# A change to a kernel

A Trainium2 kernel in raw Bass. Each change is traced through the code before it is run; then its result is given, and at the end why.

## The inputs

The reference program's inputs, by name, type and shape:

~~~text
x: float32 [16, 128, 128]
ctx_1024: float32 [16, 128, 128]
L0_xattn_Wq: float32 [128, 128]
L0_xattn_bq: float32 [128]
L0_xattn_Wk: float32 [128, 128]
L0_xattn_bk: float32 [128]
L0_xattn_Wv: float32 [128, 128]
L0_xattn_bv: float32 [128]
L0_xattn_Wo: float32 [128, 128]
L0_xattn_bo: float32 [128]
L0_ffn_Wr: float32 [128, 16]
L0_ffn_Wg: float32 [16, 128, 64]
L0_ffn_Wu: float32 [16, 128, 64]
L0_ffn_Wd: float32 [16, 64, 128]
L0_ffn_Sg: float32 [128, 128]
L0_ffn_Su: float32 [128, 128]
L0_ffn_Sd: float32 [128, 128]
~~~

## The kernel

This version passes the check below. Parts that the changes do not touch are left out, as marked.

~~~python
from contextlib import ExitStack
import numpy as np
import concourse.bass as bass
from concourse import mybir
F32 = mybir.dt.float32
F32R = mybir.dt.float32r
F16 = mybir.dt.float16
BF16 = mybir.dt.bfloat16
ALU = mybir.AluOpType
ACT = mybir.ActivationFunctionType
AX_X = mybir.AxisListType.X
P = 128
H, DH = 16, 8
HG = 4
NHG = H // HG
NB = 2
T = NB * P
E, FE = 16, 64
NCH = E * FE // P + 1
SHARED = NCH - 1
PAIRS = SHARED // 2
# ... lines 22 to 30 left out
def at_start(i):
    return isinstance(i, int) and i == 0
# ... lines 33 to 35 left out
def constants():
    i = np.arange(P)
    dist = ((BIAS_A + np.abs(i[:, None] - i[None, :])) / BIAS_SCALE).astype(np.float16)
    feature = np.arange(E * FE).reshape(SHARED, P)
    owner = np.arange(E).reshape(E // 2, 2).T.reshape(E)
    select = (owner[:, None, None] == feature[None] // FE).astype(np.float32)
    return {"c_ident": np.eye(P, dtype=np.float32), "c_dist": dist, "c_select": select}
def xattn_moe_kernel(nc, x, ctxT, wqkvoT, bqk, bv, bo, wgT, wuT, wd, wr, c_ident, c_dist, c_select, out):
    NG = x.shape[1] // NB
# ... lines 45 to 50 left out
    with stack:
# ... lines 52 to 55 left out
        def sem(name):
            return stack.enter_context(nc.semaphore(name))
        x_all = sb("x_all", [P, NG * NB, P])
        x1_all = sb("x1_all", [P, NG * NB, P])
        wT = sb("wT", [P, 4, P])
# ... lines 61 to 69 left out
        select = sb("select", [ER, SHARED, P])
# ... lines 71 to 73 left out
        bias_T = sb("bias_T", [P, 2, HG * P])
        neg_half, eps_sb = sb("neg_half", [P, NB]), sb("eps_sb", [P, NB])
        ctx_all = sb("ctx_all", [P, NG * T])
        ctx_g = sb("ctx_g", [P, T])
        stats1, mv1 = sb("stats1", [P, NB, 6]), sb("mv1", [P, NB, 2])
        ve1, rstd1 = sb("ve1", [P, NB]), sb("rstd1", [P, NB])
        xn, xnT = sb("xn", [P, NB, P]), sb("xnT", [P, T])
        qk_parts = sb("qk_parts", [P, 2, 2, T], F16)
        stacks_sb = sb("stacks_sb", [AROWS, 2, 2, H, T], F16)
# ... lines 83 to 96 left out
        x2_hi, x2_lo = sb("x2_hi", [P, T], F32R), sb("x2_lo", [P, T], F32R)
# ... lines 98 to 103 left out
        cwT = sb("cwT", [E, T])
        select_r, cwT_r = sb("select_r", [ER, SHARED, P], F32R), sb("cwT_r", [ER, T], F32R)
        cwT_hi = sb("cwT_hi", [ER, T], F32R)
        crep = sb("crep", [P, NCH - 1, T])
        th, tg = sb("th", [P, 2, T]), sb("tg", [P, 2, T])
        hid = sb("hid", [P, 2, NCH, T])
        zero, ones16 = sb("zero", [P, 1]), sb("ones16", [P, 1])
        carrier, pool_carrier = sb("carrier", [P, 1]), sb("pool_carrier", [P, 2])
        qk_dram = nc.dram_tensor("qk_dram", [2, 5, P, T], F16, kind="Internal").ap()
        cw_dram = nc.dram_tensor("cw_dram", [NG, E, T], F32, kind="Internal").ap()
        ps_s = [psum("ps_s0", [P, 512]), psum("ps_s1", [P, 512])]
# ... lines 115 to 118 left out
        ps_up = [psum("ps_up0", [P, 2, T]), psum("ps_up1", [P, 2, T])]
        ps_m = psum("ps_m", [P, 512])
        ps_nm = ps_pv[0:2 * H, T:T + P // 2].bitcast(F16)
        ps_qk, ps_v, ps_k0 = ps_st[1], ps_s[1][:, 0:T], ps_s[0][:, 0:T]
        ps_x2T, ps_lg, ps_cwT = ps_st[0][:, 0:T], ps_st[0][:, T:T + NB * E], ps_pv[0:E, 0:T]
        ps_xT = ps_st[0][:, T:2 * T]
        ps_bias = (ps_up[0][:].rearrange("p k t -> p (k t)"), ps_m[:])
        ps_dn, ps_aT, ps_o = ps_m[:, 0:T], ps_m[:, T:T + P], ps_m[:, T + P:2 * T]
        ps_spread = [bank[:, i * T:(i + 1) * T] for bank in (ps_s[0], ps_s[1], ps_st[1], ps_st[0]) for i in range(2)]
        s_x, s_wqkvo, s_small, s_ident, s_dist, s_wg, s_wu, s_wd, s_x_rest, s_ctx_rest = (
            sem(n) for n in ("s_x", "s_wqkvo", "s_small", "s_ident", "s_dist", "s_wg", "s_wu", "s_wd", "s_x_rest",
                             "s_ctx_rest"))
        s_ctx, s_qd, s_kd, s_stack, s_cwd, s_out = (sem(n) for n in ("s_ctx", "s_qd", "s_kd", "s_stack", "s_cwd", "s_out"))
        s_crep = [sem("s_crep0"), sem("s_crep1")]
        s_nm = [sem("s_nm0"), sem("s_nm1")]
        wd_half, dve_setup, act_setup = sem("wd_half"), sem("dve_setup"), sem("act_setup")
        xT_mm, q_mm, k_mm, v_mm, s_mm, nm_mm, st_mm, pv_mm, pvT_mm, aT_mm, o_mm, x2T_mm, lg_mm, cwT_mm, up_mm, dn_mm = (
            sem(n) for n in ("xT_mm", "q_mm", "k_mm", "v_mm", "s_mm", "nm_mm", "st_mm", "pv_mm", "pvT_mm", "aT_mm", "o_mm",
                             "x2T_mm", "lg_mm", "cwT_mm", "up_mm", "dn_mm"))
        xT_sb, qkhi_sb, nm_sb, exp_sb, pvev_sb, aT_sb, x2hi_sb, lexp_sb, cwT_sb, tanh_sb = (
            sem(n) for n in ("xT_sb", "qkhi_sb", "nm_sb", "exp_sb", "pvev_sb", "aT_sb", "x2hi_sb", "lexp_sb", "cwT_sb",
                             "tanh_sb"))
        st1_sb, mv1_sb, xn_sb, qklo_sb, v_sb, max_sb, nh_sb, ns_sb, rden_sb, attn_sb, x1_sb, st2_sb, mv2_sb, x2n_sb = (
            sem(n) for n in ("st1_sb", "mv1_sb", "xn_sb", "qklo_sb", "v_sb", "max_sb", "nh_sb", "ns_sb", "rden_sb",
                             "attn_sb", "x1_sb", "st2_sb", "mv2_sb", "x2n_sb"))
        x2lo_sb, lmax_sb, lsh_sb, route_sb, cw_sb, tg_sb, hid_sb, y_sb = (
            sem(n) for n in ("x2lo_sb", "lmax_sb", "lsh_sb", "route_sb", "cw_sb", "tg_sb", "hid_sb", "y_sb"))
        ve1_sb, rstd1_sb, xb_sb, ve2_sb, rstd2_sb, hc_sb, ctx_sb = (
            sem(n) for n in ("ve1_sb", "rstd1_sb", "xb_sb", "ve2_sb", "rstd2_sb", "hc_sb", "ctx_sb"))
        own = sem("pool_own")
# ... lines 149 to 155 stand in the diff
        ROUTE = 6
        def run_steps(eng, step):
            step(0, 1, 2, 3, 1)
            with eng.Fori(0, (NG - 4) // 2) as turn:
                for k in range(1, 3):
                    step(*(turn * 2 + (k + i) for i in range(4)), (k + 1) % 2)
            step(NG - 3, NG - 2, NG - 1, None, (NG - 2) % 2)
            step(NG - 2, NG - 1, None, None, (NG - 1) % 2)
        block = stack.enter_context(nc.Block())
        @block.sync
        def _(sp):
            def write_parts(p, buf):
                if not (at_start(p) or (isinstance(p, int) and p == 1)):
                    sp.wait_ge(st_mm, 2 * NHG * (p - 1))
# ... lines 170 to 176 left out
            def stack_k(p, buf):
                if at_start(p):
                    sp.wait_ge(act_pads, 1)
                elif isinstance(p, int) and p == 1:
                    sp.wait_ge(dve_pads, 2)
                sp.wait_ge(s_kd, 32 * p + 32)
                for plane, row in ((2, 0), (3, 2 * DH)):
                    src = bass.AP(qk_dram.tensor, (buf * 5 + plane) * (P * T), [[H * T, 2 * DH], [1, H * T]])
                    sp.dma_start(stacks_sb[row:row + 2 * DH, buf, 1].rearrange("r h t -> r (h t)"), src).then_inc(s_stack, 16)
            def stack_q(p, buf):
# ... lines 187 to 189 left out
                for row in (0, 2 * DH):
                    src = bass.AP(qk_dram.tensor, buf * 5 * (P * T), [[H * T, 2 * DH], [1, H * T]])
# ... lines 192 to 195 left out
            def spread_weights(f):
# ... lines 197 to 200 left out
                for part in range(2):
                    for odd in range(2):
                        src = bass.AP(cw_dram.tensor, f * (E * T) + (2 * odd + part) * (n * T), [[0, FE], [1, n * T]])
                        sp.dma_start(crep[FE * odd:FE * (odd + 1), n * part:n * part + n].rearrange("e c t -> e (c t)"),
                                     src).then_inc(s_crep[part], 16)
# ... lines 206 to 208 left out
            def load_more():
                sp.wait_ge(s_nm[0], 16)
                sp.wait_ge(s_nm[1], 16)
                sp.dma_start(ctx_all[:, 2 * T:4 * T], ctxT[:, 2 * T:4 * T]).then_inc(s_ctx, 16)
            def load_rest():
                sp.wait_ge(s_stack, 128)
                sp.dma_start(wd_sb[:], wd).then_inc(s_wd, 16)
                sp.dma_start(ctx_all[:, 4 * T:], ctxT[:, 4 * T:]).then_inc(s_ctx_rest, 16)
# ... lines 217 to 220 left out
            def step(f, a, p, q, abuf):
# ... lines 222 to 224 left out
                if p is not None: write_parts(p, 1 - abuf)
                if not at_start(a): shift_rows(a, 0, abuf)
                if p is not None: stack_k(p, 1 - abuf)
                if not at_start(a): shift_rows(a, 1, abuf)
                if p is not None: stack_q(p, 1 - abuf)
                if at_start(a): load_more()
                if f is not None:
                    spread_weights(f)
                if f is not None and not at_start(f):
# ... lines 234 to 236 left out
            sp.dma_start(wT[:], wqkvoT).then_inc(s_wqkvo, 16)
            sp.dma_start(bqk_sb[:], bqk).then_inc(s_wqkvo, 16)
            sp.dma_start(ctx_all[:, 0:2 * T], ctxT[:, 0:2 * T]).then_inc(s_ctx, 16)
# ... lines 240 to 250 left out
            store(NG - 2)
            store(NG - 1)
            sp.wait_ge(s_out, 16 * NG)
        @block.tensor
        def _(pe):
            mm = nc.tensor.matmul
            def keep_clock(n, bank=None):
                for _ in range(n):
                    nc.tensor.transpose(ps_up[1][:, 0, 0:P] if bank is None else bank, ident[:], ident[:])
            def project_x(p):
                pe.wait_ge(xn_sb, p + 1)
                for b in range(NB):
                    last = nc.tensor.transpose(ps_xT[:, b * P:(b + 1) * P], xn[:, b, :], ident[:])
                last.then_inc(xT_mm, 1)
            def project_q(p):
                pe.wait_ge(xT_sb, p + 1)
# ... lines 267 to 273 stand in the diff
                    pe.wait_ge(s_wqkvo, 32)
# ... lines 275 to 281 stand in the diff
                    pe.wait_ge(max_sb, 2 * NHG * p)
                if isinstance(p, int) and p == 2:
                    pe.wait_ge(s_ctx_rest, 16)
                for b in range(NB):
                    last = mm(ps_v[:, b * P:(b + 1) * P], ctx_g[:, b * P:(b + 1) * P], wT[:, 2, :], start=True, stop=True)
                last.then_inc(v_mm, 1)
            def scores(a, b, g, buf):
                bank, n = ps_s[g % 2], 2 * NHG * a + NHG * b + g
                if b == 0 and g == 0:
                    pe.wait_ge(s_stack, 64 * a + 64)
                    if at_start(a):
                        pe.wait_ge(s_dist, 16)
                        pe.wait_ge(act_setup, 1)
                        pe.wait_ge(own, 6)
                        pe.wait_ge(dve_pads, 1)
                        pe.wait_ge(act_pads, 1)
                    elif isinstance(a, int) and a == 1:
# ... lines 299 to 307 stand in the diff
                    last = mm(bank[:, o:o + P], qs[buf][0:ZROWS, h, b * P:(b + 1) * P],
                              ks[buf][0:ZROWS, h, b * P:(b + 1) * P],
                              start=(g > 0), stop=True, skip_group_check=True)
                last.then_inc(s_mm, 1)
            def shift_T(a, b):
                pe.wait_ge(ns_sb, 2 * a + b + 1)
                if b == 1:
                    pe.wait_ge(nm_sb, 2 * a + 1)
                nc.tensor.transpose(ps_nm, nsplit[:, b, :, :].rearrange("p s h -> p (s h)"), ident16[:]).then_inc(nm_mm, 1)
            def bias(bank, g):
                h0, first, last = HG * g, True, None
                n_split = min(max(SPLIT_SLOPES - h0, 0), HG)
                n_small = min(max(SPLIT_SLOPES + SMALL_SLOPES - h0, 0), HG) - n_split
                if n_split:
                    for part in (slope_hi, slope_lo):
                        last = mm(bank[:, 0:n_split * P], dist16[:], part[:, h0:h0 + n_split, :], start=first, stop=False,
                                  skip_group_check=True)
                        first = False
                if n_small:
                    j = h0 + n_split - SPLIT_SLOPES
                    last = mm(bank[:, n_split * P:(n_split + n_small) * P], dist16[:], slope_small[:, j:j + n_small, :],
                              start=first, stop=False, skip_group_check=True)
# ... lines 330 to 337 left out
            def scores_T(a, b, g, buf, f=None):
                bank, n = scores_bank(a, g), 2 * NHG * a + NHG * b + g
                seeded = not at_start(a) and (b, g) in ((0, 0), (1, 0), (1, 1))
                if f is not None:
# ... lines 342 to 344 left out
                if seeded and b == 0:
                    pe.wait_ge(seed0_sb, a)
                elif seeded:
                    pe.wait_ge(seed1_sb, 2 * a + g - 1)
                elif not (at_start(a) and b == 0 and g < 2):
# ... lines 350 to 356 left out
                for h in range(HG * g, HG * g + HG):
                    o = (h - HG * g) * P
                    last = mm(bank[:, o:o + P], ks[buf][:, h, b * P:(b + 1) * P], qs[buf][:, h, b * P:(b + 1) * P],
                              start=first, stop=True, skip_group_check=True)
                    first = False
                last.then_inc(st_mm, 1)
            def weigh_values(a, b, f=None):
                pe.wait_ge(exp_sb, 2 * NHG * a + NHG * (b + 1))
# ... lines 365 to 367 left out
                if f is not None:
# ... lines 369 to 371 left out
                for r in range(2):
                    n = (3, 1)[r]
                    for c in range(4):
                        h = 4 * c + 3 * r
                        last = mm(ps_pv[32 * c:32 * c + 32, r * 3 * P:(r * 3 + n) * P], v_aug[:, b, r, c, :],
                                  probs[:, b, h * P:(h + n) * P], start=True, stop=True, skip_group_check=True)
# ... lines 378 to 383 left out
            def attention_T(a, b, f):
                if at_start(a) and b == 0:
                    pe.wait_ge(bias_sb, 2)
# ... lines 387 to 389 left out
                if f is not None and not at_start(f):
                    pe.wait_ge(y_sb, f)
                nc.tensor.transpose(ps_aT, attn[:], ident[:]).then_inc(aT_mm, 1)
            def project_out(a, b):
                pe.wait_ge(aT_sb, 2 * a + b + 1)
                mm(ps_o, attnT[:], wT[:, 3, :], start=True, stop=True).then_inc(o_mm, 1)
# ... lines 396 to 400 left out
            def router(f):
                for b in range(NB):
                    for n, (u, w) in enumerate(((x2_lo, wr_hi), (x2_hi, wr_lo), (x2_hi, wr_hi))):
                        last = mm(ps_lg[:, b * E:(b + 1) * E], u[:, b * P:(b + 1) * P], w[:], start=(n == 0), stop=(n == 2))
                last.then_inc(lg_mm, 1)
            def weights_T(f, a):
                pe.wait_ge(cw_sb, f + 1)
                if a is not None:
# ... lines 409 to 412 left out
            def weights_T_twice(f):
                pe.wait_ge(cw_sb, f + 1)
                for row in (0, 32):
                    for b in range(NB):
                        last = mm(ps_pv[row:row + E, b * P:(b + 1) * P], cw[:, b, :], ident[:], start=True, stop=True,
                                  skip_group_check=True)
                last.then_inc(cwT_mm, 1)
            def up(f, c):
# ... lines 421 to 428 left out
                for k, weights in enumerate(gate_up):
                    for n, w in enumerate(weights):
                        mm(ps_up[c % 2][:, k, :], w[:, c, :], x2_hi[:], start=(k == 0 and n == 0), stop=False,
                           skip_group_check=True)
                if c == 0:
                    pe.wait_ge(x2lo_sb, f + 1)
                for k, (hi, _) in enumerate(gate_up):
                    last = mm(ps_up[c % 2][:, k, :], hi[:, c, :], x2_lo[:], start=False, stop=True, skip_group_check=True)
                last.then_inc(up_mm, 1)
            def down(f, chunks, buf, out_product=None, weighted_sb=None, by_dve=0):
                for c in chunks:
                    if c == 0:
                        if at_start(f):
                            pe.wait_ge(wd_half, 1)
                        elif out_product is None:
                            pe.wait_ge(y_sb, f)
                        if out_product is not None:
                            pe.wait_ge(x1_sb, 2 * out_product + 2)
                    if c == SHARED:
# ... lines 448 to 457 stand in the diff
                    last.then_inc(dn_mm, 1)
            def first():
                scores(0, 0, 0, 0)
                scores(0, 0, 1, 0)
                keep_clock(1)
                project_q(1)
                project_k(1)
# ... lines 465 to 485 left out
                values_T(0, 0)
                scores_T(0, 1, 2, 0)
                scores_T(0, 1, 3, 0)
                attention_T(0, 0, None)
                weigh_values(0, 1)
                project_out(0, 0)
                project_v(1)
# ... lines 493 to 513 stand in the diff
                scores(a, 1, 1, abuf)
# ... lines 515 to 529 stand in the diff
            def second_half(f, a, p, q, abuf):
                up(f, 4)
                scores_T(a, 0, 2, abuf)
                weights_T(f, a)
                scores_T(a, 0, 3, abuf)
                up(f, 5)
                if not at_start(f): down(f - 1, (8,), abuf)
                scores_T(a, 1, 0, abuf)
                weigh_values(a, 0, f)
                scores_T(a, 1, 1, abuf)
                scores_T(a, 1, 2, abuf)
                values_T(a, 0)
                up(f, 6)
                scores_T(a, 1, 3, abuf)
                attention_T(a, 0, f)
                up(f, 7)
                weigh_values(a, 1)
                project_out(a, 0)
                if p is not None: project_v(p)
                values_T(a, 1)
# ... lines 550 to 556 stand in the diff
            project_x(0)
            keep_clock(3)
            project_q(0)
            keep_clock(5)
            project_v(0)
            keep_clock(5)
            project_x(1)
            keep_clock(24)
            bias_tiles()
            keep_clock(2)
            first()
            run_steps(pe, step)
            f, last = NG - 1, (NG - 1) % 2
            def spread(*chunks):
# ... lines 571 to 590 stand in the diff
            pe.wait_ge(cwT_sb, f + 2)
            pe.wait_ge(cwTlo_sb, 1)
            pe.wait_ge(select_sb, 1)
            spread(0, 1)
            up(f, 6)
            down(f - 1, (8,), 1 - last)
            spread(2, 3)
            up(f, 7)
# ... lines 599 to 601 left out
            down(f, range(NCH), last, weighted_sb=hw_sb)
        @block.scalar
        def _(act):
            fn = nc.scalar.activation
            def x_T(p):
                act.wait_ge(xT_mm, p + 1)
                fn(xnT[:], ps_xT, ACT.Copy).then_inc(xT_sb, 1)
            def qk_first():
                act.wait_ge(s_wqkvo, 32)
                act.wait_ge(k_mm, 1)
                fn(qk_parts[:, 1, 0, :], ps_k0, ACT.Identity, bias=bqk_sb[:, 1:2]).then_inc(qkhi_sb, 1)
                x_T(0)
                act.wait_ge(dve_setup, 2)
                act.wait_ge(q_mm, 1)
                fn(qk_parts[:, 0, 0, :], ps_qk[:, 0:T], ACT.Identity, bias=bqk_sb[:, 0:1]).then_inc(qkhi_sb, 1)
            def qk_high(p, k):
                if k:
                    act.wait_ge(k_mm, p + 1)
                    act.wait_ge(s_kd, 32 * p)
                else:
                    act.wait_ge(q_mm, p + 1)
                    act.wait_ge(s_qd, 16 * p)
                fn(qk_parts[:, k, 0, :], ps_qk[:, k * T:(k + 1) * T], ACT.Identity, bias=bqk_sb[:, k:k + 1]).then_inc(qkhi_sb, 1)
            def shift_copy(a, b):
# ... lines 626 to 628 left out
                fn(nmT[:, b, :], ps_nm, ACT.Copy).then_inc(nm_sb, 1)
            def exponential(a, b, g):
                act.wait_ge(st_mm, 2 * NHG * a + NHG * b + g + 1)
                if g == 0 and not at_start(a):
                    act.wait_ge(pv_mm, 2 * a + b - 1)
                fn(probs[:, b, g * HG * P:(g + 1) * HG * P], scores_bank(a, g)[:], ACT.Exp).then_inc(exp_sb, 1)
            def seed_first(a, p):
                if p is not None:
                    act.wait_ge(qklo_sb, 2 * p + 2)
# ... lines 638 to 643 stand in the diff
                    act.wait_ge(pvT_mm, 2 * a + b)
                fn(pv_sb[:], ps_pv[:], ACT.Copy).then_inc(pvev_sb, 1)
            def attention_copy(a, b):
                act.wait_ge(aT_mm, 2 * a + b + 1)
                if not (at_start(a) and b == 0):
                    act.wait_ge(o_mm, 2 * a + b)
                fn(attnT[:], ps_aT, ACT.Copy).then_inc(aT_sb, 1)
            def norm2(a, b):
                act.wait_ge(nmr2_sb, 2 * a + b + 1)
                act.wait_ge(x1_sb, 2 * a + b + 1)
                if not at_start(a):
                    act.wait_ge(x2T_mm, a)
                fn(x2n[:, b, :], x1_all[:, a * NB + b, :], ACT.Identity, bias=nmr2[:, b:b + 1],
                   scale=rstd2[:, b:b + 1]).then_inc(x2n_sb, 1)
            def x2_high(f):
# ... lines 659 to 661 left out
                fn(x2_hi[:], ps_x2T, ACT.Copy).then_inc(x2hi_sb, 1)
            def router_exp(f):
# ... lines 664 to 666 left out
                fn(le[:], lsh[:], ACT.Exp).then_inc(lexp_sb, 1)
            def weights_copy(f):
# ... lines 669 to 671 left out
                fn(cwT[:], ps_cwT, ACT.Copy).then_inc(cwT_sb, 1)
            def tanh(f, c):
# ... lines 674 to 676 left out
                fn(th[:, c % 2, :], ps_up[c % 2][:, 0, :], ACT.Tanh, scale=0.5).then_inc(tanh_sb, 1)
            def up_weights_high():
                act.wait_ge(s_wu, 16)
                fn(wu_hi[:], wu_sb[:], ACT.Copy).then_inc(act_setup, 1)
            def first():
                qk_high(1, 1)
                qk_high(1, 0)
                shift_copy(0, 0)
                up_weights_high()
                shift_copy(0, 1)
                for b in range(NB):
                    for g in range(NHG):
                        exponential(0, b, g)
# ... lines 690 to 705 stand in the diff
                tanh(f, 2)
                seed_first(a, p)
                router_exp(f)
# ... lines 709 to 716 stand in the diff
                weights_copy(f)
                exponential(a, 0, 3)
                tanh(f, 5)
                exponential(a, 1, 0)
                values_copy(a, 0)
                exponential(a, 1, 1)
                exponential(a, 1, 2)
                exponential(a, 1, 3)
                tanh(f, 6)
# ... lines 726 to 735 stand in the diff
            nc.scalar.preload_act_table(ACT.Exp)
            act.wait_ge(zero_sb, 2)
            fill(stacks_sb[:, 0, 1], zero)
            act.wait_ge(act_pads, 1)
            act.wait_ge(dve_pads, 1)
            fill(ks[0][ZROWS:AROWS], ones16)
            act.wait_ge(s_ctx, 16)
            act.dma_start(wg_sb[:], wgT).then_inc(s_wg, 16)
# ... lines 744 to 746 left out
            for h in range(SPLIT_SLOPES):
                last = fn(slope_hi[:, h, :], ident[:], ACT.Copy, scale=float(m_hi[h]))
            last.then_inc(act_setup, 1)
            x_T(1)
            for h in range(SPLIT_SLOPES):
                fn(slope_lo[:, h, :], ident[:], ACT.Copy, scale=float(m_lo[h]))
            for j in range(SMALL_SLOPES):
                last = fn(slope_small[:, j, :], ident[:], ACT.Copy, scale=float(m[SPLIT_SLOPES + j]))
            last.then_inc(act_setup, 1)
            act.wait_ge(s_wg, 32)
            fn(wg_hi[:], wg_sb[:], ACT.Copy).then_inc(act_setup, 1)
            fn(wr_hi[:], wr_sb[:], ACT.Copy).then_inc(act_setup, 1)
            act.wait_ge(s_stack, 64)
            act.dma_start(wu_sb[:], wuT).then_inc(s_wu, 16)
            act.wait_ge(dve_pads, 2)
            fill(ks[1][ZROWS:AROWS], ones16)
            first()
            run_steps(act, step)
# ... lines 765 to 770 stand in the diff
            router_exp(f)
            tanh(f, 1)
            tanh(f, 2)
            tanh(f, 3)
            tanh(f, 4)
            act.wait_ge(cwT_mm, f + 1)
            act.wait_ge(pool_pads, 2)
            fn(cwT_hi[32:ER], ps_pv[32:ER, 0:T], ACT.Copy).then_inc(cwT_sb, 1)
            fn(cwT_r[0:E], ps_cwT, ACT.Copy).then_inc(cwT_sb, 1)
# ... lines 780 to 782 left out
        def _(dve):
# ... lines 784 to 786 left out
            def norm1_stats(p):
                if at_start(p):
                    dve.wait_ge(s_x, 16)
                elif isinstance(p, int) and p == 2:
                    dve.wait_ge(s_x, 32)
                elif isinstance(p, int) and p == 3:
                    dve.wait_ge(s_x_rest, 16)
                for b in range(NB):
                    v.bn_stats(stats1[:, b, :], x_all[:, p * NB + b, :]).then_inc(st1_sb, 1)
            def norm1_mean(p):
                dve.wait_ge(st1_sb, NB * p + NB)
                if not at_start(p):
                    dve.wait_ge(ve1_sb, p)
                carry_wait()
                for b in range(NB):
                    v.bn_aggr(mv1[:, b, :], stats1[:, b, :]).then_inc(mv1_sb, 1)
            def norm1(p):
                dve.wait_ge(rstd1_sb, p + 1)
                dve.wait_ge(mv1_sb, NB * p + NB)
                if not at_start(p):
                    dve.wait_ge(xT_mm, p)
                for b in range(NB):
                    last = v.scalar_tensor_tensor(out=xn[:, b, :], in0=x_all[:, p * NB + b, :], scalar=mv1[:, b, 0:1],
                                                  in1=rstd1[:, b:b + 1].to_broadcast([P, P]), op0=ALU.subtract, op1=ALU.mult)
                last.then_inc(xn_sb, 1)
            def qk_low(p, k):
                if at_start(p):
                    dve.wait_ge(qkhi_sb, 2 - k)
                else:
                    dve.wait_ge(qkhi_sb, 2 * p + 2)
                    if k:
                        dve.wait_ge(s_kd, 32 * p)
                    else:
                        dve.wait_ge(s_qd, 16 * p)
                bank = ps_k0 if k and at_start(p) else ps_qk[:, k * T:(k + 1) * T]
                v.scalar_tensor_tensor(out=qk_parts[:, k, 1, :], in0=bank, scalar=bqk_sb[:, k:k + 1],
                                       in1=qk_parts[:, k, 0, :], op0=ALU.add, op1=ALU.subtract).then_inc(qklo_sb, 1)
# ... lines 824 to 834 left out
            def row_max(a, b, g):
                dve.wait_ge(s_mm, 2 * NHG * a + NHG * b + g + 1)
                v.tensor_reduce(nmax[:, b, HG * g:HG * g + HG], ps_s[g % 2][:].rearrange("p (h j) -> p h j", h=HG), AX_X, ALU.max,
                                negate=True).then_inc(max_sb, 1)
            def max_high(a, b):
                dve.wait_ge(max_sb, 2 * NHG * a + NHG * (b + 1))
                v.tensor_copy(nsplit[:, b, 0, :], nmax[:, b, :]).then_inc(nh_sb, 1)
            def max_low(a, b):
                dve.wait_ge(nh_sb, 2 * a + b + 1)
                v.tensor_tensor(nsplit[:, b, 1, :], nmax[:, b, :], nsplit[:, b, 0, :], ALU.subtract).then_inc(ns_sb, 1)
            def bias_copy(g):
                dve.wait_ge(bias_mm, g + 1)
                v.tensor_copy(bias_T[:, g, :], ps_bias[g]).then_inc(bias_sb, 1)
            def seed(a, g):
                dve.wait_ge(exp_sb, 2 * NHG * a + NHG + g - 1)
                v.tensor_copy(ps_st[(g + 1) % 2][:], bias_T[:, g, :]).then_inc(seed1_sb, 1)
# ... lines 851 to 890 left out
            def route(f, i):
                if i == 0:
                    dve.wait_ge(lexp_sb, f + 1)
                else:
                    dve.wait_ge(route_sb, ROUTE * f + i)
                if i == 0:
                    last = v.tensor_reduce(lsum[:], le[:], AX_X, ALU.add)
                elif i == 1:
                    last = v.reciprocal(lrec[:], lsum[:])
                elif i == 2:
                    last = v.tensor_tensor(pr[:, :, 0:E], le[:], lrec[:].unsqueeze(2).to_broadcast([P, NB, E]), ALU.mult)
                elif i == 3:
                    carry_wait()
                    for b in range(NB):
                        last = v.max(top8[:, b, :], pr[:, b, 0:E])
                elif i == 4:
                    last = v.tensor_copy(drop8[:, :, 0:2], top8[:, :, 0:2])
                elif i == 5:
                    carry_wait()
                    for b in range(NB):
                        last = v.match_replace(rest[:, b, :], drop8[:, b, :], pr[:, b, :], 0.0)
                else:
                    if not at_start(f):
                        dve.wait_ge(cwT_mm, f)
                    v.tensor_tensor(cw[:].rearrange("p b (o c) -> p b c o", o=2), pr[:, :, 0:E].rearrange("p b (c o) -> p b c o", o=2),
                                    rest[:, :, 0:E].rearrange("p b (c o) -> p b c o", o=2), ALU.subtract).then_inc(cw_sb, 1)
                    return
                last.then_inc(route_sb, 1)
# ... lines 919 to 934 left out
            def first():
                for g in range(NHG):
                    row_max(0, 0, g)
                max_high(0, 0)
                max_low(0, 0)
                for g in range(NHG):
                    row_max(0, 1, g)
                max_high(0, 1)
                max_low(0, 1)
                qk_low(1, 1)
                qk_low(1, 0)
# ... lines 946 to 948 left out
                norm1_stats(2)
                norm1_mean(2)
# ... lines 951 to 955 left out
                norm1(2)
                values(1)
                residual1(0, 1)
                norm2_stats(0, 1)
                norm2_mean(0, 1)
            def step(f, a, p, q, abuf):
                late = not at_start(f)
                row_max(a, 0, 0)
                row_max(a, 0, 1)
                if late:
# ... lines 966 to 993 stand in the diff
                gate(f, 3)
# ... lines 995 to 1012 stand in the diff
                hidden(f, 6, 1 - abuf)
                gate(f, 7)
                residual1(a, 0)
                hidden(f, 7, 1 - abuf)
                norm2_stats(a, 0)
                row_sums(a, 1)
                norm2_mean(a, 0)
                normalise(a, 1)
                if p is not None: values(p)
                residual1(a, 1)
                norm2_stats(a, 1)
                norm2_mean(a, 1)
# ... lines 1025 to 1027 left out
            norm1_stats(0)
            norm1_mean(0)
            dve.wait_ge(s_wqkvo, 32)
            v.tensor_scalar(wT[:, 0, :], wT[:, 0, :], q_scale, None, ALU.mult).then_inc(dve_setup, 1)
            v.tensor_scalar(bqk_sb[:, 0:1], bqk_sb[:, 0:1], q_scale, None, ALU.mult).then_inc(dve_setup, 1)
            norm1(0)
            qk_low(0, 1)
            norm1_stats(1)
            norm1_mean(1)
            qk_low(0, 0)
            norm1(1)
            values(0)
            v.memset(stacks_sb[:, 1].bitcast(F32), 0.0).then_inc(dve_pads, 1)
            bias_copy(0)
            bias_copy(1)
            first()
            run_steps(dve, step)
            f, last = NG - 1, (NG - 1) % 2
            def weigh_chunk(c):
                dve.wait_ge(spread_mm, c // 2 + 1)
# ... lines 1048 to 1060 stand in the diff
            hidden(f, 0, last)
            router_shift(f)
            gate(f, 1)
            route(f, 0)
            hidden(f, 1, last)
            for i in range(1, 4):
                route(f, i)
            gate(f, 2)
            route(f, 4)
            hidden(f, 2, last)
            route(f, 5)
            route(f, 6)
# ... lines 1073 to 1077 left out
            v.tensor_tensor(cwT_r[32:ER], ps_pv[32:ER, 0:T], cwT_hi[32:ER].bitcast(F32), ALU.subtract).then_inc(cwTlo_sb, 1)
# ... lines 1079 to 1097 left out
        def _(pool):
# ... lines 1099 to 1128 left out
            def copy_ctx(p):
                if at_start(p):
                    pool.wait_ge(s_ctx, 16)
                else:
                    if isinstance(p, int) and p == 2:
                        pool.wait_ge(s_ctx, 32)
                    pool.wait_ge(v_mm, p)
                carry_wait(0)
                g.tensor_copy(ctx_g[:], ctx_all[:, bass.ds(p * T, T)]).then_inc(ctx_sb, 1)
            def weigh_experts(f, pair, buf):
                if pair in (0, PAIRS // 2):
                    pool.wait_ge(s_crep[2 * pair // PAIRS], 32 * f + 32)
                pool.wait_ge(hid_sb, NCH * f + 2 * pair + 2)
                for c in (2 * pair, 2 * pair + 1):
# ... lines 1143 to 1149 stand in the diff
                if p is not None:
                    copy_ctx(p)
# ... lines 1152 to 1160 stand in the diff
            g.memset(v_aug[:], 1.0).then_inc(own, 1)
            g.memset(pr[:, :, E:], -1.0).then_inc(own, 1)
            g.memset(drop8[:], -1.0).then_inc(own, 1)
            pool.wait_ge(own, 5)
            pool.wait_ge(zero_sb, 1)
            step(None, None, None, 0, 0)
            pool.wait_ge(rstd1_sb, 1)
            copy_ctx(0)
            pool.wait_ge(ctx_sb, 1)
            inverse_deviation1(1)
            pool.wait_ge(s_ident, 16)
            pool.wait_ge(rstd1_sb, 2)
            g.tensor_copy(ident16[:], ident[:]).then_inc(own, 1)
            g.memset(select[:], 0.0).then_inc(pool_pads, 1)
            g.memset(cwT_r[:].bitcast(F32), 0.0).then_inc(pool_pads, 1)
# ... lines 1176 to 1183 stand in the diff
    import concourse.bacc as bacc
    from concourse.bass_utils import run_bass_kernel_spmd
    def rows(a):
        return np.ascontiguousarray(a)
    def by_dim(w):
        return np.asarray(w).reshape(H, DH, -1).transpose(2, 1, 0).reshape(P, P)
    x, ctx = np.asarray(x), np.asarray(ctx_1024)
    B = x.shape[0]
    arrays = {
        "x": rows(x.transpose(1, 0, 2)),
        "ctxT": rows(ctx.transpose(2, 0, 1).reshape(P, B * P)),
        "wqkvoT": rows(np.stack([by_dim(L0_xattn_Wq), by_dim(L0_xattn_Wk), np.asarray(L0_xattn_Wv).T,
                                 np.asarray(L0_xattn_Wo).T], axis=1)),
        "bqk": rows(np.stack([np.asarray(b).reshape(H, DH).T.reshape(P) for b in (L0_xattn_bq, L0_xattn_bk)], axis=1)),
# ... lines 1198 to 1214 left out
~~~

## The check

Each version is built for the chip and then run in the instruction-level simulator with its race detector on. The run must end, and the outputs must be finite and agree with the reference within bounds. A version can fail by a data race, a semaphore race, a deadlock, NaN or inf, wrong values, a read of memory that it has not written, or a refusal by the build. The simulator fills memory that was never written with NaN and refuses most reads of bytes that still belong to an earlier tile.

## Change 1, to the kernel above

~~~diff
--- before.py
+++ after.py
@@ -149,7 +149,7 @@
         s_select, select_sb, cwTlo_sb, spread_mm, hw_sb = (
             sem(n) for n in ("s_select", "select_sb", "cwTlo_sb", "spread_mm", "hw_sb"))
         bias_mm, bias_sb = sem("bias_mm"), sem("bias_sb")
-        seed0_sb, seed1_sb = sem("seed0_sb"), sem("seed1_sb")
+        seed0_sb, seed1_sb, seeds_sb = sem("seed0_sb"), sem("seed1_sb"), sem("seeds_sb")
         nmr2_sb, minus_sb, hv_sb = sem("nmr2_sb"), sem("minus_sb"), sem("hv_sb")
         zero_sb, dve_pads, act_pads, pool_pads = (
             sem(n) for n in ("zero_sb", "dve_pads", "act_pads", "pool_pads"))
@@ -267,7 +267,7 @@
                 if at_start(p):
                     pe.wait_ge(dve_setup, 2)
                     pe.wait_ge(s_wqkvo, 32)
-                mm(ps_qk[:, 0:T], wT[:, 0, :], xnT[:], start=True, stop=True, skip_group_check=True).then_inc(q_mm, 1)
+                mm(ps_qk[:, 0:T], wT[:, 0, :], xnT[:], start=at_start(p), stop=True, skip_group_check=True).then_inc(q_mm, 1)
             def project_k(p):
                 if at_start(p):
                     pe.wait_ge(s_ctx, 16)
@@ -275,7 +275,7 @@
                 elif isinstance(p, int) and p == 2:
                     pe.wait_ge(s_ctx, 32)
                 mm(ps_k0 if at_start(p) else ps_qk[:, T:2 * T], wT[:, 1, :], ctx_all[:, bass.ds(p * T, T)],
-                   start=at_start(p), stop=True, skip_group_check=True).then_inc(k_mm, 1)
+                   start=True, stop=True, skip_group_check=True).then_inc(k_mm, 1)
             def project_v(p):
                 pe.wait_ge(ctx_sb, p + 1)
                 if not at_start(p):
@@ -299,9 +299,11 @@
                         pe.wait_ge(act_pads, 3)
                 elif b == 0 and g == 1:
                     pe.wait_ge(v_sb, a + 1)
-                else:
+                elif g > 0 or at_start(a):
                     pe.wait_ge(max_sb, n - 1)
-                if g == 0:
+                if g == 0 and not at_start(a):
+                    pe.wait_ge(seeds_sb, 2 * a - 1 + b)
+                elif g == 0:
                     mm(bank[:], dist16[:], slope_hi[:, 0:HG, :], start=True, stop=False, skip_group_check=True)
                 for h in range(HG * g, HG * g + HG):
                     o = (h - HG * g) * P
@@ -448,10 +450,10 @@
                         pe.wait_ge(hid_sb, NCH * f + NCH)
                     elif weighted_sb is not None:
                         pe.wait_ge(weighted_sb, c + 1)
-                    elif by_dve and 2 <= c < 2 + by_dve:
-                        pe.wait_ge(hv_sb, c - 1)
+                    elif by_dve and 4 <= c < 4 + by_dve:
+                        pe.wait_ge(hv_sb, c - 3)
                     else:
-                        pe.wait_ge(hc_sb, SHARED * f + c + 1 - by_dve)
+                        pe.wait_ge(hc_sb, SHARED * f + c + 1 - (by_dve if c > 4 else 0))
                     for b in range(NB):
                         last = mm(ps_dn[:, b * P:(b + 1) * P], hid[:, buf, c, b * P:(b + 1) * P], wd_sb[:, c, :],
                                   start=(c == 0 and b == 0), stop=(c == SHARED), skip_group_check=True)
@@ -493,21 +495,20 @@
                 values_T(0, 1)
                 attention_T(0, 1, None)
                 project_x(2)
-                project_out(0, 1)
             def step(f, a, p, q, abuf):
                 def late_down(*chunks):
                     if not at_start(f): down(f - 1, chunks, abuf, f)
                 scores(a, 0, 0, abuf)
+                project_out(f, 1)
                 scores(a, 0, 1, abuf)
                 if p is not None:
+                    project_k(p)
                     project_q(p)
-                    project_k(p)
-                late_down(0)
-                late_down(1)
+                late_down(0, 1, 2, 3)
                 scores(a, 0, 2, abuf)
                 scores(a, 0, 3, abuf)
                 expert_in_T(f)
-                late_down(2)
+                late_down(4, 5)
                 up(f, 0)
                 up(f, 1)
                 scores(a, 1, 0, abuf)
@@ -515,15 +516,12 @@
                 shift_T(a, 0)
                 router(f)
                 up(f, 2)
-                late_down(3)
-                late_down(4)
                 scores(a, 1, 2, abuf)
                 scores(a, 1, 3, abuf)
                 up(f, 3)
-                late_down(5)
+                late_down(6)
                 scores_T(a, 0, 0, abuf)
                 scores_T(a, 0, 1, abuf, f=f)
-                late_down(6)
                 late_down(7)
                 shift_T(a, 1)
                 second_half(f, a, p, q, abuf)
@@ -550,7 +548,6 @@
                 up(f, 8)
                 attention_T(a, 1, f)
                 if q is not None: project_x(q)
-                project_out(a, 1)
             pe.wait_ge(s_ident, 16)
             keep_clock(7)
             project_k(0)
@@ -571,20 +568,19 @@
                 for c in chunks:
                     last = mm(ps_spread[c], select_r[:, c, :], cwT_r[:], start=True, stop=True, skip_group_check=True)
                 last.then_inc(spread_mm, 1)
+            project_out(f, 1)
             keep_clock(6, ps_st[1][:, 0:P])
-            down(f - 1, (0, 1), 1 - last, f)
-            down(f - 1, (2, 3), 1 - last, by_dve=2)
+            down(f - 1, range(4), 1 - last, f)
+            down(f - 1, (4, 5), 1 - last, by_dve=2)
             expert_in_T(f)
             keep_clock(5, ps_st[1][:, 0:P])
             up(f, 0)
             router(f)
             up(f, 1)
             up(f, 2)
-            down(f - 1, (4,), 1 - last, by_dve=2)
             up(f, 3)
-            down(f - 1, (5,), 1 - last, by_dve=2)
+            down(f - 1, (6,), 1 - last, by_dve=2)
             up(f, 4)
-            down(f - 1, (6,), 1 - last, by_dve=2)
             weights_T_twice(f)
             up(f, 5)
             down(f - 1, (7,), 1 - last, by_dve=2)
@@ -638,6 +634,11 @@
                 if isinstance(a, int) and a == 1:
                     act.wait_ge(bias_sb, 2)
                 fn(ps_st[1][:], bias_T[:, 0, :], ACT.Copy).then_inc(seed0_sb, 1)
+            def seed_scores(a, b):
+                act.wait_ge(max_sb, 2 * NHG * a + (NHG - 1 if b else -1))
+                if isinstance(a, int) and a == 1 and b == 0:
+                    act.wait_ge(bias_sb, 2)
+                fn(ps_s[0][:], bias_T[:, 0, :], ACT.Copy).then_inc(seeds_sb, 1)
             def values_copy(a, b):
                 act.wait_ge(pv_mm, 2 * a + b + 1)
                 if not (at_start(a) and b == 0):
@@ -690,16 +691,18 @@
                         if (b, g) == (1, 0): values_copy(0, 0)
                 attention_copy(0, 0)
                 values_copy(0, 1)
+                seed_scores(1, 0)
                 attention_copy(0, 1)
                 x_T(2)
-                norm2(0, 0)
                 act.wait_ge(s_wd, 16)
                 fn(wd_sb[:], wd_sb[:], ACT.Copy, scale=0.5).then_inc(wd_half, 1)
             def step(f, a, p, q, abuf):
+                if p is not None: qk_high(p, 1)
+                norm2(f, 0)
+                if p is not None: qk_high(p, 0)
                 norm2(f, 1)
-                if p is not None: qk_high(p, 1)
                 x2_high(f)
-                if p is not None: qk_high(p, 0)
+                seed_scores(a, 1)
                 tanh(f, 0)
                 tanh(f, 1)
                 shift_copy(a, 0)
@@ -709,8 +712,8 @@
                 tanh(f, 3)
                 exponential(a, 0, 0)
                 shift_copy(a, 1)
-                second_half(f, a, q)
-            def second_half(f, a, q):
+                second_half(f, a, p, q)
+            def second_half(f, a, p, q):
                 exponential(a, 0, 1)
                 tanh(f, 4)
                 exponential(a, 0, 2)
@@ -726,10 +729,10 @@
                 attention_copy(a, 0)
                 tanh(f, 7)
                 values_copy(a, 1)
+                if p is not None: seed_scores(p, 0)
                 attention_copy(a, 1)
                 if q is not None: x_T(q)
                 tanh(f, 8)
-                norm2(a, 0)
             def fill(tile, column):
                 words = tile.bitcast(F32)
                 fn(words, bass.AP(column, 0, [[1, words.shape[0]]] + [[0, n] for n in words.shape[1:]]), ACT.Copy).then_inc(act_pads, 1)
@@ -765,6 +768,7 @@
             f = NG - 1
             act.wait_ge(s_select, 32)
             fn(select_r[:], select[:], ACT.Copy).then_inc(select_sb, 1)
+            norm2(f, 0)
             norm2(f, 1)
             x2_high(f)
             tanh(f, 0)
@@ -966,28 +970,28 @@
                     gate(f - 1, 8)
                     hidden(f - 1, 8, abuf)
                 row_max(a, 0, 2)
+                if p is not None: qk_low(p, 1)
                 x2_low(f)
                 row_max(a, 0, 3)
                 max_high(a, 0)
+                if p is not None: qk_low(p, 0)
+                max_low(a, 0)
                 gate(f, 0)
-                max_low(a, 0)
                 hidden(f, 0, 1 - abuf)
-                if p is not None: qk_low(p, 1)
                 row_max(a, 1, 0)
-                if p is not None: qk_low(p, 0)
                 gate(f, 1)
                 row_max(a, 1, 1)
                 hidden(f, 1, 1 - abuf)
                 router_max(f)
-                row_max(a, 1, 2)
                 router_shift(f)
                 gate(f, 2)
                 hidden(f, 2, 1 - abuf)
+                row_max(a, 1, 2)
+                route(f, 0)
                 row_max(a, 1, 3)
                 max_high(a, 1)
-                route(f, 0)
+                route(f, 1)
                 max_low(a, 1)
-                route(f, 1)
                 route(f, 2)
                 second_half(f, a, p, q, abuf)
             def second_half(f, a, p, q, abuf):
@@ -995,18 +999,18 @@
                 route(f, 3)
                 hidden(f, 3, 1 - abuf)
                 route(f, 4)
-                if q is not None: norm1_stats(q)
                 route(f, 5)
                 route(f, 6)
                 gate(f, 4)
-                if q is not None: norm1_mean(q)
+                if q is not None: norm1_stats(q)
                 hidden(f, 4, 1 - abuf)
                 seed(a, 0)
+                if q is not None: norm1_mean(q)
                 seed(a, 1)
                 gate(f, 5)
-                if q is not None: norm1(q)
                 hidden(f, 5, 1 - abuf)
                 if not at_start(f): residual2(f - 1)
+                if q is not None: norm1(q)
                 row_sums(a, 0)
                 normalise(a, 0)
                 gate(f, 6)
@@ -1048,13 +1052,13 @@
                 dve.wait_ge(hid_sb, NCH * f + c + 1)
                 v.tensor_tensor(hid[:, last, c, :], hid[:, last, c, :], ps_spread[c], ALU.mult).then_inc(hw_sb, 1)
             def weigh_late(c):
-                dve.wait_ge(s_crep[0], 32 * (f - 1) + 32)
+                dve.wait_ge(s_crep[1], 32 * (f - 1) + 32)
                 dve.wait_ge(hid_sb, NCH * (f - 1) + c + 1)
                 v.tensor_tensor(hid[:, 1 - last, c, :], hid[:, 1 - last, c, :], crep[:, c, :], ALU.mult).then_inc(hv_sb, 1)
             gate(f - 1, 8)
             hidden(f - 1, 8, 1 - last)
-            weigh_late(2)
-            weigh_late(3)
+            weigh_late(4)
+            weigh_late(5)
             x2_low(f)
             gate(f, 0)
             router_max(f)
@@ -1143,7 +1147,7 @@
                     g.tensor_tensor(hid[:, buf, c, :], hid[:, buf, c, :], crep[:, c, :], ALU.mult).then_inc(hc_sb, 1)
             def step(f, a, p, q, abuf):
                 if f is not None and not at_start(f):
-                    for pair in range(1, PAIRS):
+                    for pair in range(2, PAIRS):
                         weigh_experts(f - 1, pair, abuf)
                 if a is not None:
                     add_bo(a)
@@ -1152,9 +1156,11 @@
                 if q is not None:
                     inverse_deviation1(q)
                 if a is not None:
+                    if f is not None:
+                        weigh_experts(f, 0, 1 - abuf)
                     inverse_deviation2(a, 0)
                     if f is not None:
-                        weigh_experts(f, 0, 1 - abuf)
+                        weigh_experts(f, 1, 1 - abuf)
                     inverse_deviation2(a, 1)
             g.memset(neg_half[:], -0.5).then_inc(own, 1)
             g.memset(eps_sb[:], EPS).then_inc(own, 1)
@@ -1176,8 +1182,7 @@
             pool.wait_ge(own, 6)
             step(None, 0, 1, 2, 0)
             run_steps(pool, step)
-            for pair in range(2, PAIRS):
-                weigh_experts(NG - 2, pair, (NG - 2) % 2)
+            weigh_experts(NG - 2, PAIRS - 1, (NG - 2) % 2)
 def kernel(x, ctx_1024, L0_xattn_Wq, L0_xattn_bq, L0_xattn_Wk, L0_xattn_bk, L0_xattn_Wv, L0_xattn_bv, L0_xattn_Wo,
            L0_xattn_bo, L0_ffn_Wr, L0_ffn_Wg, L0_ffn_Wu, L0_ffn_Wd, L0_ffn_Sg, L0_ffn_Su, L0_ffn_Sd):
     import numpy as np
~~~

### Trace

1. Inventory, in diff order.
- A new semaphore `seeds_sb`.
- `project_q` gets `start=at_start(p)` and `project_k` gets `start=True`. Both use bank `ps_st[1]`; `project_k(0)` uses `ps_s[0]`.
- `scores` waits `seeds_sb` for g == 0, a > 0, in place of the dist16 matmul and `max_sb`.
- `down`: the chunks weighted by DVE become 4 and 5 (`hv_sb`), and the `hc_sb` count changes.
- PE `first` and `step`: `project_out(.,1)` moves to the next step, k goes before q, and the late_down groups change. The PE tail follows.
- ACT: `seed_scores` writes `ps_s[0]`, `norm2(.,0)` moves, and the qk_high order changes.
- DVE: qk_low, route and norm1 are reordered, and `weigh_late` takes 4 and 5 with `s_crep[1]`.
- Pool: step runs pairs 2 and 3 late and pairs 0 and 1 early. The tail runs only pair `PAIRS - 1`.

2. `seeds_sb` counts. ACT `first` calls `seed_scores(1, 0)`, giving 1. The step with a=1 calls `seed_scores(1, 1)`, giving 2, then `seed_scores(2, 0)`, giving 3. PE waits `2 * a - 1 + b`: 1, 2, 3 for (1,0), (1,1), (2,0). In the last step p is None, so no seed is made for a further step, and no further scores wait for one. The counts match.

3. Do the seeds overwrite scores still being read? `seed_scores(a, 1)` waits max_sb >= 8a+3, so row_max(a,0,2), the last reader of `ps_s[0]` in that half, is done. `seed_scores(p, 0)` waits 8p-1, so row_max(p-1,1,2) is done. For a=1 the early value is 7, past the (0,1,2) read. PE does not write that bank before its `seeds_sb` wait. These waits also replace the removed `max_sb` wait, so the bank is ordered.

4. Do matmuls without start add to the seed? The g=2 scores use `start=(g > 0)` for each head, and each start clears the bank's bits, so only columns 384:512 keep set bits. The Trainium skill's PSUM page says a matmul without first_mm overwrites where the bit is clear. The bias of heads 0 to 2 is therefore dropped from these scores. They feed only `nmax`, a shift that groups g > 0 already compute with no printed bias. The shift cancels in a softmax only while the exponentials stay finite.

5. The q/k flags in the step. `project_k(p)` starts, clears the bank and sets bits on T:2T. `project_q(p)` then finds 0:T clear and overwrites. That order is sound. Is the bank free when k comes first, without the `xT_sb` wait ahead of it? `weigh_values(f, 1)` waited `exp_sb` at 8f+8, so all exponentials of f have read their banks. Closed.

6. The flags in PE `first`. The printed lines there, outside every hunk, are `project_q(1)` and then `project_k(1)`. `project_q(0)` wrote `ps_st[1][:, 0:T]` with start=True, so those bits are set. The calls between target other banks: keep_clock `ps_up[1]`, project_v `ps_s[1]`, project_x(1) `ps_st[0]`, bias_tiles `ps_bias` in ps_up[0] and ps_m, and scores `ps_s`. Then `project_q(1)` runs with start=False, so it adds q(0) into q(1). `project_k(1)` clears bits afterwards but not data. ACT `qk_high(1, 0)` reads the sum. The two batches of p = 1 get wrong attention.

7. `project_out(f, 1)` after `scores(a, 0, 0)`. It waits aT_sb >= 2f+2 from attention_copy(f,1), at the end of the previous ACT step. DVE `residual1(f, 1)` waits for it. Scores (a,0,0) needs s_stack and the seed, and the DVE work behind both comes before that residual in DVE order. Its v_sb wait belongs to g=1, behind project_out. ACT qk_high(p,1) waits k_mm, and project_k follows project_out. No cycle appears.

8. `norm2(f, 0)` moves from the end of ACT step f to the start of the next, and once before `norm2(f, 1)` in the tail. Its x1_sb and nmr2_sb waits travel with it. DVE waits for qk_high before x2_low, and ACT needs nothing later from DVE to get there. Closed by order.

9. `down` counts in the tail, f-1 = NG-2. Chunks 0..3 wait 8f'+1..8f'+4. Chunks 4 and 5 wait hv_sb 1 and 2. Chunks 6 and 7 wait 8f'+7-2 = 8f'+5 and 8f'+6. Pool gives four increments from pairs 0 and 1, then two from pair 3. The values agree.

10. Pool and the crep parts: SHARED is 8, PAIRS is 4. `spread_weights` fills chunks n*part onward, with `s_crep[part]`; each part covers four chunks. Pool waits only when `pair in (0, PAIRS // 2)`: pair 0 waits part 0 and pair 2 waits part 1. In step, `range(2, PAIRS)` starts at 2, so its wait is kept. Early pair 1 follows pair 0 and is covered.

11. The tail is now `weigh_experts(NG - 2, PAIRS - 1, (NG - 2) % 2)`, pair 3. It is not in (0, 2), so the only printed wait before its reads is hid_sb >= 9(NG-2)+8. It reads `crep[:, 6, :]` and `crep[:, 7, :]`, written by the two part-1 DMAs. The removed loop contained pair 2, which held the `s_crep[1]` wait at 32(NG-2)+32.

12. Could another path order it? DVE waits `s_crep[1]` only in `weigh_late(4)` and `(5)`, after `hidden(f - 1, 8)`, and Pool's target is reached by `hidden(f-1, 7)`, earlier in DVE order. Pool's wait on `s_crep[0]` covers only part 0. The Trainium skill's DMA page says DMAs on one queue do not complete in order and only the full completion count shows landed data. So issue order on SP supplies nothing, and the read is unordered against the DMA write.

13. DVE `weigh_late(4)` and `(5)` wait `s_crep[1]` themselves and write chunks disjoint from Pool's 6 and 7. They are fine.

14. Ranking. Beside the dropped bias, two faults stand. The tail read of `crep` chunks 6 and 7 lacks its DMA wait on every schedule, which a race detector meets during the run. The q(0)+q(1) sum is equally certain but shows only when the outputs are compared. The forecast is a data race on `crep` between the part-1 DMAs and the Pool tail, with wrong values as the alternative should the race go unreported.

Verdict before the run: it fails with a data race (chance of passing: 4 in 100).

### Result

The version failed with a data race.

~~~text
PsumBankConflict: PSUM bank conflict (core 0): Activation READ(ps_st1) and the earlier PE WRITE(ps_st1) both use PSUM bank 3, partitions 0-31, and nothing orders them: the earlier instruction is PE instruction #206 and engine Activation is only synchronized with PE instructions through #205.
Prior Instruction I-610 :  PE Matmult wait:S[xT_sb]>=3 out=[dt.float32@ps_st1_set:[[512, 128], [1, 256]]] in=[dt.float32@xnT_set:[[256, 128], [1, 256]], dt.float32@wT_set:[[512, 128], [1, 128]]] start_tensor_calc=False stop_tensor_calc=True tile_size=(128, 128) tile_position=(0, 0)  update:S[q_mm]++1
Current Instruction I-2254 : ACT Activation wait:S[s_kd]>=64 out=[dt.float16@qk_parts_set+512:[[1024, 128], [1, 256]]] in=[dt.float32@ps_st1_set+256:[[512, 128], [1, 256]], dt.float32@bqk_sb_set+1:[[2, 128], [1, 1]], 1, 0] func=ActivationFunctionType.Identity  update:S[qkhi_sb]++1
~~~

## Trying a fix

The message pairs the matmul of `project_q(2)` (`xT_sb` >= 3, columns 0:T of `ps_st1`) with the Activation of `qk_high(2, 1)` (`s_kd` >= 64, columns T:2T). ACT is synchronized with PE only through #205; the conflicting write is #206. The change put `project_k(p)` before `project_q(p)`, so `k_mm` no longer covers the q write, and both engines use bank 3 unordered. The k branch needs a `q_mm` wait too; this keeps k first. Step 5 checked only earlier readers. Three slips beside it are mended. Step 6: PE `first` still runs q before k, so it is swapped. Step 11: the Pool tail lacks its `s_crep[1]` wait. Step 4: every head of g=2 starts anew, leaving the bits of three heads clear and their seed lost; only the first head should start.

~~~diff
--- before.py
+++ after.py
@@ -310,5 +310,5 @@
                     last = mm(bank[:, o:o + P], qs[buf][0:ZROWS, h, b * P:(b + 1) * P],
                               ks[buf][0:ZROWS, h, b * P:(b + 1) * P],
-                              start=(g > 0), stop=True, skip_group_check=True)
+                              start=(g > 0 and h == HG * g), stop=True, skip_group_check=True)
                 last.then_inc(s_mm, 1)
             def shift_T(a, b):
@@ -463,6 +463,6 @@
                 scores(0, 0, 1, 0)
                 keep_clock(1)
+                project_k(1)
                 project_q(1)
-                project_k(1)
                 scores(0, 0, 2, 0)
                 keep_clock(3)
@@ -614,4 +614,5 @@
                 if k:
                     act.wait_ge(k_mm, p + 1)
+                    act.wait_ge(q_mm, p + 1)
                     act.wait_ge(s_kd, 32 * p)
                 else:
@@ -1183,4 +1184,5 @@
             step(None, 0, 1, 2, 0)
             run_steps(pool, step)
+            pool.wait_ge(s_crep[1], 32 * (NG - 2) + 32)
             weigh_experts(NG - 2, PAIRS - 1, (NG - 2) % 2)
 def kernel(x, ctx_1024, L0_xattn_Wq, L0_xattn_bq, L0_xattn_Wk, L0_xattn_bk, L0_xattn_Wv, L0_xattn_bv, L0_xattn_Wo,
~~~

ACT now reads the k half only after both projections have completed. `project_q(p)` needs `xT_sb` from an earlier ACT instruction, so the added wait forms no cycle. With k first in `first`, q overwrites cleared bits; `project_x(1)` already places the old readers of the bank earlier. The Pool count is the one that `weigh_late` uses. The main remaining risk is a hidden conflict around the moved `norm2`, `project_out` or early pair 1, whose waits are partly left out. Chance of passing: 77 in 100.

The patched version passed the check.

The run confirms that the four edits pass together; no edit was tried alone, and the patched version was not run on a chip. The patch cures the conflict: the ACT read of the k half now follows the q matmul. It gives up the overlap of that read with `project_q(p)`, but keeps k first. Putting q back first, with its `start` flags, would also serve. The flag, seed and `crep` slips rest on the code alone.

## Why change 1 failed

The Trainium skill's PSUM page gives the rule: engines must be kept apart by bank and quadrant, even at disjoint columns. Overlap on a chip raises `PSUM_COLLISION`, and colliding reads mostly return wrong data. Before change 1 the same ACT waits stood, protected by the q-then-k order: the tensor-engine page says matmuls complete in program order, so the wait on the k matmul covered q as well.

The trace in hindsight. The trace reached a data race by a wrong cause. Step 5 decided the miss: "That order is sound" and "Closed" looked at bits and earlier exponentials, and not at ACT's later read of the k half. Step 14's "a data race on `crep` between the part-1 DMAs and the Pool tail" is not the reported pair; the conflict arose at p = 2 on `ps_st1`.

The tail race of steps 11 and 12 holds by the printed waits; the patched version adds `pool.wait_ge(s_crep[1], 32 * (NG - 2) + 32)`. The q(0)+q(1) sum of step 6 is removed by running `project_k(1)` before `project_q(1)` in PE `first`. Step 4's dropped bias is gone too, with `h == HG * g`. None of these three was run alone. Step 10's four chunks per part rested on a left-out `n`.

To carry over. When two matmuls that share a PSUM bank are swapped, check each reader's semaphore: a wait on the first matmul no longer covers the second, and disjoint columns do not prevent the bank conflict.
